# A change to a kernel

A Trainium2 kernel in raw Bass. Each change is traced through the code before it is run; then its result is given, and at the end why.

## The inputs

From the reference program:

~~~python
kernel_name = 'mk_vit_tower_d1_tok_img768_r4_924ded'
~~~

The reference program's inputs, by name, type and shape:

~~~text
x: float32 [8, 3, 128, 128]
L0_tok_gamma: float32 [3840]
L0_tok_beta: float32 [3840]
L0_tok_W: float32 [3840, 192]
L0_tok_b: float32 [192]
L0_attn_W_in: float32 [902, 192]
L0_attn_conv_w: float32 [512, 1, 4]
L0_attn_conv_b: float32 [512]
L0_attn_dt_bias: float32 [6]
L0_attn_A_log: float32 [6]
L0_attn_D_param: float32 [6]
L0_attn_norm_w: float32 [384]
L0_attn_W_out: float32 [192, 384]
L0_ffn_Ws: float32 [192, 9]
L0_ffn_bs: float32 [9]
L0_ffn_W1: float32 [9, 192, 768]
L0_ffn_b1: float32 [9, 768]
L0_ffn_W2: float32 [9, 768, 192]
L0_ffn_b2: float32 [9, 192]
~~~

## The kernel

This version passes the check below. Lines that stand in the diff are not repeated here, as marked.

~~~python
import concourse.bass as bass
from concourse import mybir
# ... lines 3 to 8 stand in the diff
P = 128
TOKENS, D = 512, 192
TILES = TOKENS // P
IMGS, SEQ = 8, 64
PATCH, CH = 16, 3
SHIFTS = 5
FEATS = PATCH * PATCH * CH * SHIFTS
EXT = PATCH + 2
KT = 8
DH = D // 2
DI, DS, NH, HD = 384, 64, 6, 64
NC4 = (DI + 2 * DS) // P
TAPS = 4
# ... lines 22 to 34 stand in the diff
V_CB = V_CW + NC4 * TAPS
V_DTB = V_CB + NC4
V_ALOG = V_DTB + NH
V_DPAR = V_ALOG + NH
# ... lines 39 to 46 stand in the diff
            return ctx.enter_context(nc.sbuf_tensor(name, shape, dt))
        def sem(name):
            return ctx.enter_context(nc.semaphore(name))
        cst = sb("cst", [P, C_N])
        vec = sb("vec", [P, V_N])
        win = sb("win", [DH, 2, 2 * DI + 2 * DS + NH])
# ... lines 53 to 59 stand in the diff
        place = [0]
        def view(*dims):
            n = 1
            for d in dims:
                n *= d
            a = arena[:, place[0]:place[0] + n]
            place[0] += n
            if len(dims) == 2:
                a = a.rearrange("p (a b) -> p a b", b=dims[1])
            if len(dims) == 3:
                a = a.rearrange("p (a b c) -> p a b c", b=dims[1], c=dims[2])
            return a
        wtok = view(KT, SHIFTS, D)
        xT = view(KT, TOKENS)
        wc = view(KT, D + 1)
        xT2 = view(2, TOKENS)
        place[0] = 0
        acc = view(NC4, TOKENS)
        xs = view(DI // P, TOKENS)
        Bt = view(TOKENS)
        Ct = view(TOKENS)
        zs = view(TILES, DI)
        segr = view(2, NH, P)
        E = view(2, NH, P)
        x_tm = view(TILES, DI)
        xdt = view(TILES, DI)
        xD = view(TILES, DI)
# ... lines 87 to 92 stand in the diff
        uT = sb("uT", [DH, 2, TOKENS])
        yzT = sb("yzT", [P, TILES, DI])
        coefT = sb("coefT", [NE, TOKENS])
        mv = sb("mv", [P, TILES, 2])
        bns = sb("bns", [P, TILES, 6])
        bna = sb("bna", [P, TILES, 2])
        var = sb("var", [P, TILES])
        rs_i = sb("rs_i", [P, TILES], I32)
        rs_y = sb("rs_y", [P, TILES])
        rs_t = sb("rs_t", [P, TILES])
        nmr = sb("nmr", [P, TILES])
        dtx = sb("dtx", [P, TILES, NH])
        dta = sb("dta", [P, TILES, NH])
        dt = sb("dt", [P, TILES, NH])
        adt = sb("adt", [P, TILES, NH])
        ea = sb("ea", [P, NH])
        ss = sb("ss", [P, TILES])
        sq = sb("sq", [P, DI])
        lg = sb("lg", [P, TILES, NE])
        ex = sb("ex", [P, TILES, NE])
        oh = sb("oh", [P, TILES, NE])
# ... lines 114 to 131 stand in the diff
        s_xbc, s_z, s_cv0, s_cv, s_xs = (sem(n) for n in ("s_xbc", "s_z", "s_cv0", "s_cv", "s_xs"))
        s_dtx, s_sp, s_ea, s_zs, s_adt = (sem(n) for n in ("s_dtx", "s_sp", "s_ea", "s_zs", "s_adt"))
        s_segr, s_seg, s_E, s_gt, s_gtm = (sem(n) for n in ("s_segr", "s_seg", "s_E", "s_gt", "s_gtm"))
        s_xt, s_xtm, s_xD, s_xdt, s_M = (sem(n) for n in ("s_xt", "s_xtm", "s_xD", "s_xdt", "s_M"))
# ... lines 136 to 141 stand in the diff
        @block.sync
        def _(sp):
            sp.dma_start(vec[:], vec_d).then_inc(s_vec, 16)
            for t in range(KT):
                sp.dma_start(wtok[:, t], wtok_d[t]).then_inc(s_wt[t], 16)
            sp.dma_start(win[:], win_d).then_inc(s_win, 16)
# ... lines 148 to 158 stand in the diff
        def _(pool):
            pool.memset(ones[:], 1.0).then_inc(s_ones, 1)
            pool.wait_ge(s_vec, 16)
            pool.wait_ge(s_wout, 16)
            for c in range(DI // P):
                pool.tensor_scalar(wout[:, c], wout[:, c], vec[:, V_NW + c:V_NW + c + 1], None,
                                   ALU.mult).then_inc(s_wo, 1)
            pool.wait_ge(s_cst, 16)
            for i in range(TILES):
                pool.wait_ge(s_adt, 1)
                if i >= 2:
                    pool.wait_ge(s_seg, i - 1)
                a = adt[:, i, :].unsqueeze(2).to_broadcast([P, NH, P])
                c = cum.unsqueeze(1).to_broadcast([P, NH, P])
                pool.tensor_tensor(segr[:, i % 2], c, a, ALU.mult).then_inc(s_segr, 1)
            for i in range(TILES):
                pool.wait_ge(s_xtm, i + 1)
                dpar = vec[:, V_DPAR:V_DPAR + NH].unsqueeze(2).to_broadcast([P, NH, HD])
# ... lines 177 to 182 stand in the diff
            def link(ins):
                done[0] += 1
                ins.then_inc(c_act, 1)
                act.wait_ge(c_act, done[0])
            act.dma_start(cst[:], const_d).then_inc(s_cst, 16)
            for g in range(KT // 2):
                act.dma_start(xT[:, 2 * g:2 * g + 2], xT_d[:, 2 * g:2 * g + 2]).then_inc(s_x[g], 16)
            for t in range(KT):
                act.wait_ge(s_x[t // 2], 16)
                if t >= 2:
                    act.wait_ge(s_sqd, t - 1)
                act.activation(xT2[:, t % 2], xT[:, t], ACT.Square).then_inc(s_sq, 1)
            act.wait_ge(s_vec, 16)
            act.activation(ea[:], vec[:, V_ALOG:V_ALOG + NH], ACT.Exp).then_inc(s_ea, 1)
            act.wait_ge(s_ut, 2)
            act.activation(uT[:, 0], ps[0:DH, 5], ACT.Copy).then_inc(s_utc, 1)
            for n in range(NC4):
                c = (n + 3) % NC4
                act.wait_ge(s_xbc, n + 1)
                act.activation(acc[:, c], ps[:, c], ACT.Identity,
                               bias=vec[:, V_CB + c:V_CB + c + 1],
                               scale=vec[:, V_CW + c * TAPS + TAPS - 1:V_CW + c * TAPS + TAPS]).then_inc(s_cv0, 1)
            act.wait_ge(s_dtx, 1)
            link(act.activation(dta[:], dtx[:], ACT.Abs))
            link(act.activation(dta[:], dta[:], ACT.Exp, scale=-1.0))
            act.activation(dta[:], dta[:], ACT.Ln, bias=1.0).then_inc(s_sp, 1)
            for i in range(TILES):
                act.activation(zs[:, i], ps[:, 4 + i, 0:DI], ACT.Silu).then_inc(s_zs, 1)
            for n in range(NC4):
                c = (n + 3) % NC4
                act.wait_ge(s_cv, n + 1)
                if c == 3:
                    act.activation(Bt[0:DS, :], acc[0:DS, c], ACT.Silu).then_inc(s_xs, 1)
                    act.activation(Ct[0:DS, :], acc[DS:P, c], ACT.Silu).then_inc(s_xs, 1)
                else:
                    act.activation(xs[:, c], acc[:, c], ACT.Silu).then_inc(s_xs, 1)
            def decay(i):
                act.wait_ge(s_seg, i + 1)
                if i >= 2:
                    act.wait_ge(s_y, i - 1)
                b = 4 + 2 * (i % 2)
                act.activation(E[:, i % 2].rearrange("p (g h) l -> p g (h l)", g=2), ps[:, b:b + 2, 0:DI],
                               ACT.Exp).then_inc(s_E, 1)
            decay(0)
            decay(1)
            for i in range(TILES):
                act.wait_ge(s_xt, i + 1)
                act.activation(x_tm[:, i], ps[:, XB[i], 0:DI], ACT.Copy).then_inc(s_xtm, 1)
            decay(2)
            decay(3)
            for i in range(TILES):
                act.wait_ge(s_yz, i + 1)
                if i:
                    act.wait_ge(s_ss, i)
                act.activation(sq[:], x_tm[:, i], ACT.Square, accum_out=ss[:, i:i + 1]).then_inc(s_ss, 1)
                act.wait_ge(s_yt, i + 1)
                act.activation(yzT[:, i], ps[:, 4 + i, 0:DI], ACT.Copy).then_inc(s_ytc, 1)
            act.wait_ge(s_u2t, 2)
            act.activation(uT[:, 0], ps[0:DH, 4], ACT.Copy).then_inc(s_u2c, 1)
            act.wait_ge(s_lgs, 1)
# ... lines 243 to 256 stand in the diff
            def link(ins):
                done[0] += 1
                ins.then_inc(c_dve, 1)
                dve.wait_ge(c_dve, done[0])
            def rsqrt(v, y):
                link(dve.tensor_scalar(rs_i[:], v.bitcast(I32), 1, None, ALU.logical_shift_right))
                link(dve.tensor_scalar(y.bitcast(I32), rs_i[:], -1.0, float(MAGIC), ALU.mult, ALU.add))
                for _ in range(3):
                    link(dve.tensor_tensor(rs_t[:], y, y, ALU.mult))
                    link(dve.tensor_tensor(rs_t[:], rs_t[:], v, ALU.mult))
                    link(dve.tensor_scalar(rs_t[:], rs_t[:], -0.5, 1.5, ALU.mult, ALU.add))
                    link(dve.tensor_tensor(y, y, rs_t[:], ALU.mult))
            def layernorm():
                for i in range(TILES):
                    link(dve.bn_stats(bns[:, i], h[:, i]))
                for i in range(TILES):
                    link(dve.bn_aggr(bna[:, i], bns[:, i]))
                link(dve.tensor_scalar(var[:], bna[:, :, 1], EPS, None, ALU.add))
                rsqrt(var[:], rs_y[:])
                link(dve.scalar_tensor_tensor(nmr[:], bna[:, :, 0], -1.0, rs_y[:], ALU.mult, ALU.mult))
            dve.wait_ge(s_cst, 16)
            dve.tensor_copy(wc[:, :, D], cst[:, C_MULT:C_MULT + KT]).then_inc(s_mult, 1)
            dve.wait_ge(s_vec, 16)
            for t in range(KT):
                dve.wait_ge(s_wt[t], 16)
                for s in range(SHIFTS):
                    g = vec[:, V_GAMMA + s * KT + t:V_GAMMA + s * KT + t + 1]
                    if s == 0:
                        link(dve.tensor_scalar(wc[:, t, 0:D], wtok[:, t, s], g, None, ALU.mult))
                    elif s < SHIFTS - 1:
                        link(dve.scalar_tensor_tensor(wc[:, t, 0:D], wtok[:, t, s], g, wc[:, t, 0:D], ALU.mult, ALU.add))
                    else:
                        dve.scalar_tensor_tensor(wc[:, t, 0:D], wtok[:, t, s], g, wc[:, t, 0:D],
                                                 ALU.mult, ALU.add).then_inc(s_wc, 1)
            dve.wait_ge(s_tok, 1)
            link(dve.tensor_copy(csc[:, 0:D], ps[:, 4, 0:D]))
            link(dve.tensor_tensor(csc[:, D:2 * D], ps[:, 4, D:2 * D], vec[:, V_TOKB:V_TOKB + D], ALU.add))
            link(dve.tensor_scalar(mv[:], ps[:, 0:TILES, D:D + 2], 1.0 / FEATS, None, ALU.mult))
            link(dve.tensor_tensor(var[:], mv[:, :, 0], mv[:, :, 0], ALU.mult))
            link(dve.tensor_tensor(var[:], mv[:, :, 1], var[:], ALU.subtract))
            link(dve.tensor_scalar(var[:], var[:], 0.0, EPS, ALU.max, ALU.add))
            rsqrt(var[:], rs_y[:])
            link(dve.scalar_tensor_tensor(nmr[:], mv[:, :, 0], -1.0, rs_y[:], ALU.mult, ALU.mult))
            for i in range(TILES):
                link(dve.scalar_tensor_tensor(h[:, i], csc[:, 0:D], nmr[:, i:i + 1], csc[:, D:2 * D], ALU.mult, ALU.add))
                link(dve.scalar_tensor_tensor(h[:, i], ps[:, i, 0:D], rs_y[:, i:i + 1], h[:, i], ALU.mult, ALU.add))
            layernorm()
            for i in range(TILES):
                dve.tensor_scalar(u[:, i], h[:, i], rs_y[:, i:i + 1], nmr[:, i:i + 1],
                                  ALU.mult, ALU.add).then_inc(s_u, 1)
            dve.wait_ge(s_ut, 2)
            dve.tensor_copy(uT[:, 1], ps[0:DH, 6]).then_inc(s_utc, 1)
            dve.wait_ge(s_z, TILES)
            dtb = vec[:, V_DTB:V_DTB + NH].unsqueeze(1).to_broadcast([P, TILES, NH])
            dve.tensor_tensor(dtx[:], ps[:, 4:8, DI:DI + NH], dtb, ALU.add).then_inc(s_dtx, 1)
            dve.wait_ge(s_sp, 1)
            dve.wait_ge(s_ea, 1)
            link(dve.scalar_tensor_tensor(dt[:], dtx[:], 0.0, dta[:], ALU.max, ALU.add))
            eab = ea[:].unsqueeze(1).to_broadcast([P, TILES, NH])
            dve.scalar_tensor_tensor(adt[:], dt[:], -1.0, eab, ALU.mult, ALU.mult).then_inc(s_adt, 1)
            for n in range(NC4):
                c = (n + 3) % NC4
                dve.wait_ge(s_cv0, n + 1)
                for k in range(1, TAPS):
                    w = vec[:, V_CW + c * TAPS + TAPS - 1 - k:V_CW + c * TAPS + TAPS - k]
                    a3 = acc[:, c].rearrange("p (b l) -> p b l", l=SEQ)[:, :, k:]
                    p3 = ps[:, c].rearrange("p (b l) -> p b l", l=SEQ)[:, :, 0:SEQ - k]
                    ins = dve.scalar_tensor_tensor(a3, p3, w, a3, ALU.mult, ALU.add)
                    if k < TAPS - 1:
                        link(ins)
                    else:
                        ins.then_inc(s_cv, 1)
            dve.wait_ge(s_gt, 1)
            cumb = cum.unsqueeze(1).to_broadcast([P, TILES, P])
            link(dve.tensor_tensor(GTm[:], ps[:, 3].rearrange("p (t l) -> p t l", l=P), cumb, ALU.mult))
            def mix(i):
                dve.wait_ge(s_E, i + 1)
                g = GTm[:, i].unsqueeze(1).to_broadcast([P, NH, P])
                dve.tensor_tensor(E[:, i % 2], E[:, i % 2], g, ALU.mult).then_inc(s_M, 1)
                dve.wait_ge(s_xtm, i + 1)
                x3 = x_tm[:, i].rearrange("p (h d) -> p h d", d=HD)
                o3 = xdt[:, i].rearrange("p (h d) -> p h d", d=HD)
                dve.tensor_tensor(o3, x3, dt[:, i].unsqueeze(2).to_broadcast([P, NH, HD]), ALU.mult).then_inc(s_xdt, 1)
            def gate(i):
                dve.wait_ge(s_y, i + 1)
                dve.wait_ge(s_xD, i + 1)
                link(dve.tensor_tensor(xD[:, i], ps[:, YB[i], 0:DI], xD[:, i], ALU.add))
                dve.wait_ge(s_zs, TILES)
                dve.tensor_tensor(x_tm[:, i], xD[:, i], zs[:, i], ALU.mult).then_inc(s_yz, 1)
            mix(0)
            mix(1)
            gate(0)
            mix(2)
            gate(1)
            mix(3)
            gate(2)
            gate(3)
            dve.wait_ge(s_ss, TILES)
            link(dve.tensor_scalar(var[:], ss[:], 1.0 / DI, EPS, ALU.mult, ALU.add))
            rsqrt(var[:], rs_y[:])
            for i in range(TILES):
                dve.wait_ge(s_o, i + 1)
                link(dve.scalar_tensor_tensor(h[:, i], ps[:, YB[i], 0:D], rs_y[:, i:i + 1], h[:, i], ALU.mult, ALU.add))
            layernorm()
            for i in range(TILES):
                dve.tensor_scalar(u[:, i], h[:, i], rs_y[:, i:i + 1], nmr[:, i:i + 1],
                                  ALU.mult, ALU.add).then_inc(s_u2, 1)
            dve.wait_ge(s_u2t, 2)
            dve.tensor_copy(uT[:, 1], ps[0:DH, 5]).then_inc(s_u2c, 1)
            dve.wait_ge(s_lg, 1)
            bsb = vec[:, V_BS:V_BS + NE].unsqueeze(1).to_broadcast([P, TILES, NE])
            iob = iota.unsqueeze(1).to_broadcast([P, TILES, NE])
            def wide(a):
                return a.unsqueeze(2).to_broadcast([P, TILES, NE])
            link(dve.tensor_tensor(lg[:], ps[:, 6, 0:TILES * NE].rearrange("p (t e) -> p t e", e=NE), bsb, ALU.add))
            link(dve.tensor_reduce(m4[:], lg[:], AX.X, ALU.max))
            dve.tensor_tensor(lg[:], lg[:], wide(m4[:]), ALU.subtract).then_inc(s_lgs, 1)
            dve.wait_ge(s_lgs, 1)
            link(dve.tensor_scalar(oh[:], lg[:], 0.0, -float(NE), ALU.is_equal, ALU.mult))
# ... lines 376 to 397 stand in the diff
            pe.wait_ge(s_ones, 1)
            pe.wait_ge(s_vec, 16)
            pe.wait_ge(s_mult, 1)
            for t in range(KT):
                pe.wait_ge(s_wt[t], 16)
                for s in range(SHIFTS):
                    b = vec[:, V_BETA + s * KT + t:V_BETA + s * KT + t + 1].to_broadcast([P, P])
                    mm(ps[:, 4, D:2 * D], b, wtok[:, t, s], start=(t == 0 and s == 0),
                       stop=(t == KT - 1 and s == SHIFTS - 1), skip_group_check=True)
                pe.wait_ge(s_wc, t + 1)
                mm(ps[:, 4, 0:D], ones[:], wc[:, t, 0:D], start=False, stop=(t == KT - 1), skip_group_check=True)
                pe.wait_ge(s_x[t // 2], 16)
                for i in range(TILES):
                    mm(ps[:, i, 0:D + 1], xT[:, t, i * P:(i + 1) * P], wc[:, t], start=(t == 0),
                       stop=(t == KT - 1), skip_group_check=True)
                pe.wait_ge(s_sq, t + 1)
                for i in range(TILES):
                    last = mm(ps[:, i, D + 1:D + 2], xT2[:, t % 2, i * P:(i + 1) * P], wc[:, t, D:D + 1],
                              start=False, stop=(t == KT - 1), skip_group_check=True)
                last.then_inc(s_sqd, 1)
                if t == KT - 1:
                    mm(ps[:, 7, 0:1], ones[:, :], ones[:, 0:1], start=True, stop=True).then_inc(s_tok, 1)
            def turn(src, produced, banks, turned):
                for i in range(TILES):
                    pe.wait_ge(produced, i + 1)
                    for k in range(2):
                        last = pe.transpose(ps[0:DH, banks[k], i * P:(i + 1) * P],
                                            src[:, i, k * DH:(k + 1) * DH], ident)
                last.then_inc(turned, 2)
            pe.wait_ge(s_cst, 16)
            turn(u, s_u, (5, 6), s_ut)
            pe.wait_ge(s_utc, 2)
            pe.wait_ge(s_win, 16)
            for n in range(NC4):
                c = (n + 3) % NC4
                for k in range(2):
                    last = mm(ps[:, c], win[:, k, XC0 + c * P:XC0 + (c + 1) * P], uT[:, k],
                              start=(k == 0), stop=(k == 1))
                last.then_inc(s_xbc, 1)
            for i in range(TILES):
                for k in range(2):
                    last = mm(ps[:, 4 + i, 0:XC0], uT[:, k, i * P:(i + 1) * P], win[:, k, 0:XC0],
                              start=(k == 0), stop=(k == 1))
                last.then_inc(s_z, 1)
            def segments(i):
                pe.wait_ge(s_segr, i + 1)
                pe.wait_ge(s_zs, TILES)
                if i >= 2:
                    pe.wait_ge(s_E, i - 1)
                for g in range(2):
                    last = mm(ps[:, 4 + 2 * (i % 2) + g, 0:DI], strict,
                              segr[:, i % 2, 3 * g:3 * g + 3].rearrange("p h l -> p (h l)"), start=True, stop=True)
                last.then_inc(s_seg, 1)
            def ssd(i):
                pe.wait_ge(s_M, i + 1)
                pe.wait_ge(s_xdt, i + 1)
                pe.wait_ge(s_xtm, TILES)
                for n in range(NH):
                    last = mm(ps[:, YB[i], n * HD:(n + 1) * HD], E[:, i % 2, n], xdt[:, i, n * HD:(n + 1) * HD],
                              start=True, stop=True)
                last.then_inc(s_y, 1)
            def turn_y(i):
                pe.wait_ge(s_yz, i + 1)
                pe.wait_ge(s_E, 3 if i < 2 else 4)
                for c in range(DI // P):
                    last = pe.transpose(ps[:, 4 + i, c * P:(c + 1) * P], x_tm[:, i, c * P:(c + 1) * P], ident)
                last.then_inc(s_yt, 1)
            pe.wait_ge(s_xs, 2)
            for i in range(TILES):
                r = slice(i * P, (i + 1) * P)
                last = mm(ps[:, 3, r], Bt[0:DS, r], Ct[0:DS, r], start=True, stop=True)
            last.then_inc(s_gt, 1)
            segments(0)
            segments(1)
            pe.wait_ge(s_xs, NC4 + 1)
            for i in range(TILES):
                if i == 3:
                    pe.wait_ge(s_xtm, 1)
                for c in range(DI // P):
                    last = pe.transpose(ps[:, XB[i], c * P:(c + 1) * P], xs[:, c, i * P:(i + 1) * P], ident)
                last.then_inc(s_xt, 1)
            ssd(0)
            segments(2)
            ssd(1)
            segments(3)
            turn_y(0)
            ssd(2)
            turn_y(1)
            ssd(3)
            turn_y(2)
            turn_y(3)
            pe.wait_ge(s_wo, DI // P)
            for i in range(TILES):
                pe.wait_ge(s_ytc, i + 1)
                for c in range(DI // P):
                    last = mm(ps[:, YB[i], 0:D], yzT[:, i, c * P:(c + 1) * P], wout[:, c],
                              start=(c == 0), stop=(c == DI // P - 1))
                last.then_inc(s_o, 1)
            turn(u, s_u2, (4, 5), s_u2t)
            pe.wait_ge(s_u2c, 2)
            pe.wait_ge(s_small, 32)
            for i in range(TILES):
                for k in range(2):
# ... lines 501 to 534 stand in the diff
    from concourse.bass_utils import run_bass_kernel_spmd
    a = {k: np.asarray(v) for k, v in inputs.items()}
    def wrap(rows):
        full = np.zeros((KT * P,) + rows.shape[1:], rows.dtype)
        full[:rows.shape[0]] = rows
        return np.moveaxis(full.reshape((KT, P) + rows.shape[1:]), 1, 0)
    xp = np.pad(a["x"], ((0, 0), (0, 0), (1, 1), (1, 1)))
    n = a["x"].shape[2] // PATCH
    cut = np.stack([xp[:, :, PATCH * i:PATCH * i + EXT, PATCH * j:PATCH * j + EXT]
                    for i in range(n) for j in range(n)], 1)
    xT = wrap(cut.transpose(3, 2, 4, 0, 1).reshape(EXT * CH * EXT, TOKENS))
    offset = [(1, 1), (1, 0), (1, 2), (0, 1), (2, 1)]
    def spread(v):
        v = v.reshape((PATCH, PATCH, SHIFTS, CH) + v.shape[1:])
        out = np.zeros((SHIFTS, EXT, CH, EXT) + v.shape[4:], v.dtype)
        for s, (r, c) in enumerate(offset):
            out[s, r:r + PATCH, :, c:c + PATCH] = np.swapaxes(v[:, :, s], 1, 2)
        out = np.moveaxis(out, 0, 3)
        return wrap(out.reshape((EXT * CH * EXT, SHIFTS) + v.shape[4:]))
    wtok = np.ascontiguousarray(spread(a["L0_tok_W"]).swapaxes(0, 1))
    gamma = spread(a["L0_tok_gamma"]).transpose(0, 2, 1).reshape(P, SHIFTS * KT)
    beta = spread(a["L0_tok_beta"]).transpose(0, 2, 1).reshape(P, SHIFTS * KT)
    def rows(v):
        return np.broadcast_to(v.reshape(1, -1), (P, v.size))
    def cols(v):
        v = v.reshape(-1, P, v.size // v.shape[0])
        return v.transpose(1, 0, 2).reshape(P, -1)
# ... lines 562 to 568 stand in the diff
    win = win.reshape(2, DH, -1).transpose(1, 0, 2)
    wout = a["L0_attn_W_out"].T.reshape(DI // P, P, D).transpose(1, 0, 2)
    ws = a["L0_ffn_Ws"].reshape(2, DH, NE).transpose(1, 0, 2)
    w1 = a["L0_ffn_W1"].reshape(NE, 2, DH, FF).transpose(0, 2, 1, 3)
    w2 = a["L0_ffn_W2"].reshape(NE, FC, P, D).transpose(0, 2, 1, 3)
    k, m = np.arange(P)[:, None], np.arange(P)[None, :]
    same = k // SEQ == m // SEQ
    seen = np.zeros((EXT, CH, EXT), np.float32)
# ... lines 577 to 589 stand in the diff
    return r.results[0]["out"].reshape(IMGS, SEQ, D)
~~~

## The check

Each version is built for the chip and then run in the instruction-level simulator with its race detector on. The run must end, and the outputs must be finite and agree with the reference within bounds. A version can fail by a data race, a semaphore race, a deadlock, NaN or inf, wrong values, a read of memory that it has not written, or a refusal by the build. The simulator fills memory that was never written with NaN and refuses most reads of bytes that still belong to an earlier tile. The race detector takes semaphore waits and drains, with what follows from them, as order. Queue order serves between TensorE's matmuls and transposes, except in the row-tile case below; on another engine it does not order a compute instruction's write after an earlier compute instruction's read, whatever the distance. It also counts as data races, when nothing orders them, two engines on one PSUM bank and 32-partition quadrant, reads included; two matmuls from different row tiles of one tiling mode into one bank and quadrant; and two Pool instructions in which different Q7 cores both read or both write the same 16 partitions, the cores being counted from each operand's start partition. A wait on an engine's compute instruction covers its earlier compute instructions. Most reads of SBUF or PSUM bytes last written under another tensor's name are refused, padding included.

## Change 1, to the kernel above

~~~diff
--- before.py
+++ after.py
@@ -3,6 +3,7 @@
 from contextlib import ExitStack
 FP32 = mybir.dt.float32
 I32 = mybir.dt.int32
+U32 = mybir.dt.uint32
 ALU = mybir.AluOpType
 ACT = mybir.ActivationFunctionType
 AX = mybir.AxisListType
@@ -22,13 +23,19 @@
 XB = (0, 1, 2, 0)
 YB = (3, 1, 2, 0)
 NE, FF = 9, 768
+NR = NE - 1
+FH = FF // 2
+SLOTS = (TOKENS + NR * (P - 1)) // P
 FC = FF // P
 EPS = 1e-5
 MAGIC = 0x5F3759DF
 C_ID, C_STRICT, C_CUM = 0, P, 2 * P
 C_MULT = 3 * P
 C_IOTA = C_MULT + KT
-C_N = C_IOTA + NE
+C_BEFORE = C_IOTA + 16
+C_LANE = C_BEFORE + P
+C_TOK = C_LANE + P
+C_N = C_TOK + TILES
 V_GAMMA, V_BETA = 0, SHIFTS * KT
 V_TOKB = 2 * SHIFTS * KT
 V_CW = V_TOKB + D
@@ -39,8 +46,8 @@
 V_NW = V_DPAR + NH
 V_BS = V_NW + DI // P
 V_B1 = V_BS + NE
-V_N = V_B1 + NE * FC
-def vit_tower(nc, xT_d, wtok_d, const_d, vec_d, win_d, wout_d, ws_d, b2_d, w1_d, w2_d, out_d):
+V_N = V_B1 + FC
+def vit_tower(nc, xT_d, wtok_d, const_d, vec_d, win_d, wout_d, ws_d, b2_d, b1_d, w1_d, w2_d, rows_d, sorted_d, out_d):
     ctx = ExitStack()
     with ctx:
         def sb(name, shape, dt=FP32):
@@ -53,7 +60,7 @@
         wout = sb("wout", [P, DI // P, D])
         ws = sb("ws", [DH, 2, NE])
         b2 = sb("b2", [NE, D])
-        w1 = sb("w1", [DH, NE, 2, FF])
+        w1 = sb("w1", [DH + 1, NE, 2, FF])
         w2 = sb("w2", [P, NE, FC, D])
         ones = sb("ones", [P, P])
         arena = sb("arena", [P, 14352])
@@ -87,6 +94,13 @@
         GTm = view(TILES, P)
         place[0] = 0
         hT = view(FC, TOKENS)
+        xg = view(2, D)
+        xgT = view(2, 2, P)
+        hid = view(2, FF)
+        hidT = view(2, FF)
+        y_s = view(2, D)
+        y_t = view(TILES, D)
+        pos1 = view(TILES, P)
         csc = sb("csc", [P, 2 * D])
         h = sb("h", [P, TILES, D])
         u = sb("u", [P, TILES, D])
@@ -114,18 +128,36 @@
         coef = sb("coef", [P, TILES, NE])
         m4 = sb("m4", [P, TILES])
         p4 = sb("p4", [P, TILES])
+        gate_sel = sb("gate_sel", [P, TILES])
+        cnt = sb("cnt", [P, 2, TILES, NR])
+        tot = sb("tot", [P, NR])
+        more = sb("more", [P, NR, TILES])
+        need = sb("need", [P, NR])
+        end = sb("end", [P, NR])
+        base = sb("base", [P, TILES, NR])
+        slot = sb("slot", [P, TILES])
+        slot_u = sb("slot_u", [P, TILES], U32)
+        s_hi = sb("s_hi", [P, TILES], I32)
+        s_lo = sb("s_lo", [P, TILES], I32)
+        f_hi = sb("f_hi", [P, TILES])
+        f_lo = sb("f_lo", [P, TILES])
+        tile1 = sb("tile1", [P, TILES, SLOTS])
+        tok_u = sb("tok_u", [P, SLOTS], U32)
+        past = sb("past", [P, SLOTS, NR])
+        who = sb("who", [P, SLOTS])
+        who_i = sb("who_i", [P, SLOTS], I32)
         s4 = sb("s4", [P, TILES])
         ps = ctx.enter_context(nc.psum_tensor("ps", [P, 8, 512], FP32))
         ident = cst[:, C_ID:C_ID + P]
         strict = cst[:, C_STRICT:C_STRICT + P]
         cum = cst[:, C_CUM:C_CUM + P]
         iota = cst[:, C_IOTA:C_IOTA + NE]
+        before = cst[:, C_BEFORE:C_BEFORE + P]
         XC0 = DI + NH
         s_cst, s_vec, s_win, s_wout, s_small = (sem(n) for n in ("s_cst", "s_vec", "s_win", "s_wout", "s_small"))
         s_x = [sem(f"s_x{i}") for i in range(4)]
         s_wt = [sem(f"s_wt{t}") for t in range(KT)]
-        s_w1 = [sem(f"s_w1_{e}") for e in range(NE)]
-        s_w2 = [sem(f"s_w2_{e}") for e in range(NE)]
+        s_w1, s_w2, s_wr = sem("s_w1"), sem("s_w2"), sem("s_wr")
         s_ones, s_wc, s_mult, s_sq = sem("s_ones"), sem("s_wc"), sem("s_mult"), sem("s_sq")
         s_sqd, s_tok = sem("s_sqd"), sem("s_tok")
         s_u, s_ut, s_utc = sem("s_u"), sem("s_ut"), sem("s_utc")
@@ -136,6 +168,14 @@
         s_y, s_yz, s_ss, s_yt, s_ytc, s_o = (sem(n) for n in ("s_y", "s_yz", "s_ss", "s_yt", "s_ytc", "s_o"))
         s_wo, s_u2, s_u2t, s_u2c, s_lg = (sem(n) for n in ("s_wo", "s_u2", "s_u2t", "s_u2c", "s_lg"))
         s_lgs, s_ex, s_coef, s_ct, s_ctc = (sem(n) for n in ("s_lgs", "s_ex", "s_coef", "s_ct", "s_ctc"))
+        s_rows, s_oh, s_rank, s_where, s_tok1, s_idx, s_who = (sem(n) for n in (
+            "s_rows", "s_oh", "s_rank", "s_where", "s_tok1", "s_idx", "s_who"))
+        s_xg = [sem("s_xg0"), sem("s_xg1")]
+        s_one, s_g, s_gc, s_l1, s_hg, s_ht, s_htd, s_hta = (sem(n) for n in (
+            "s_one", "s_g", "s_gc", "s_l1", "s_hg", "s_ht", "s_htd", "s_hta"))
+        s_l2, s_ys = sem("s_l2"), sem("s_ys")
+        s_yw = [sem("s_yw0"), sem("s_yw1")]
+        s_yt2 = [sem(f"s_yt2_{i}") for i in range(TILES)]
         s_b2o, s_hid, s_gel, s_eo, s_acc, s_out = (sem(n) for n in ("s_b2o", "s_hid", "s_gel", "s_eo", "s_acc", "s_out"))
         c_dve, c_act, c_pool = sem("c_dve"), sem("c_act"), sem("c_pool")
         block = ctx.enter_context(nc.Block())
@@ -148,11 +188,19 @@
             sp.dma_start(wout[:], wout_d).then_inc(s_wout, 16)
             sp.dma_start(ws[:], ws_d).then_inc(s_small, 16)
             sp.dma_start(b2[:], b2_d).then_inc(s_small, 16)
-            for e in range(NE):
-                sp.dma_start(w1[:, e], w1_d[e]).then_inc(s_w1[e], 16)
-                sp.dma_start(w2[:, e], w2_d[e]).then_inc(s_w2[e], 16)
-            for i in range(TILES):
-                sp.wait_ge(s_acc, TILES * (NE + 1) - TILES + i + 1)
+            sp.dma_start(w1[0:DH, 0], w1_d[0]).then_inc(s_w1, 16)
+            sp.dma_start(w2[:, 0], w2_d[0]).then_inc(s_w2, 16)
+            sp.dma_start(w1[DH:DH + 1, :, 1, :], b1_d).then_inc(s_wr, 16)
+            for e in range(1, NE):
+                sp.dma_start(w1[0:DH, e], w1_d[e]).then_inc(s_wr, 16)
+                sp.dma_start(w2[:, e], w2_d[e]).then_inc(s_wr, 16)
+            sp.wait_ge(s_u2, TILES)
+            sp.dma_start(rows_d.rearrange("(i p) d -> p i d", p=P), u[:]).then_inc(s_rows, 16)
+            for j in range(SLOTS):
+                sp.wait_ge(s_ys, j + 1)
+                sp.dma_start(sorted_d[j * P:(j + 1) * P, :], y_s[:, j % 2]).then_inc(s_yw[j % 2], 16)
+            for i in range(TILES):
+                sp.wait_ge(s_acc, TILES + i + 1)
                 sp.dma_start(out_d[i * P:(i + 1) * P, :], h[:, i]).then_inc(s_out, 16)
             sp.wait_ge(s_out, 16 * TILES)
         @block.gpsimd
@@ -177,6 +225,18 @@
                 x3 = x_tm[:, i].rearrange("p (h d) -> p h d", d=HD)
                 o3 = xD[:, i].rearrange("p (h d) -> p h d", d=HD)
                 pool.tensor_tensor(o3, x3, dpar, ALU.mult).then_inc(s_xD, 1)
+            pool.wait_ge(s_rows, 16)
+            pool.wait_ge(s_idx, 1)
+            for j in range(SLOTS):
+                if j >= 2:
+                    pool.wait_ge(s_g, j - 1)
+                pool.indirect_dma_start(xg[:, j % 2], None, rows_d,
+                                        bass.IndirectOffsetOnAxis(ap=tok_u[:, j:j + 1], axis=0)).then_inc(s_xg[j % 2], 16)
+            pool.wait_ge(s_yw[0], 16 * ((SLOTS + 1) // 2))
+            pool.wait_ge(s_yw[1], 16 * (SLOTS // 2))
+            for i in range(TILES):
+                pool.indirect_dma_start(y_t[:, i], None, sorted_d,
+                                        bass.IndirectOffsetOnAxis(ap=slot_u[:, i:i + 1], axis=0)).then_inc(s_yt2[i], 16)
         @block.scalar
         def _(act):
             done = [0]
@@ -243,14 +303,25 @@
             act.activation(ex[:], lg[:], ACT.Exp).then_inc(s_ex, 1)
             act.wait_ge(s_ct, 1)
             act.activation(coefT[:], ps[0:NE, 7], ACT.Copy).then_inc(s_ctc, 1)
-            for e in range(NE):
-                for f in range(FC):
-                    n = e * FC + f
-                    act.wait_ge(s_hid, n + 1)
-                    if e >= 1 and f == 0:
-                        act.wait_ge(s_eo, TILES * e)
-                    act.activation(hT[:, f], ps[:, n % 2], ACT.Gelu,
-                                   bias=vec[:, V_B1 + n:V_B1 + n + 1]).then_inc(s_gel, 1)
+            for f in range(FC):
+                act.wait_ge(s_hid, f + 1)
+                act.activation(hT[:, f], ps[:, f % 2], ACT.Gelu, bias=vec[:, V_B1 + f:V_B1 + f + 1]).then_inc(s_gel, 1)
+            def hidden(j):
+                act.wait_ge(s_l1, j + 1)
+                if j >= 2:
+                    act.wait_ge(s_ht, j - 1)
+                act.activation(hid[:, j % 2].rearrange("p (g f) -> p g f", g=2),
+                               ps[:, 2 * (j % 2):2 * (j % 2) + 2, 0:FH], ACT.Gelu).then_inc(s_hg, 1)
+            def hidden_half(j):
+                act.wait_ge(s_ht, j + 1)
+                if j >= 2:
+                    act.wait_ge(s_l2, j - 1)
+                act.activation(hidT[:, j % 2, FH:FF], ps[:, 5, 0:FH], ACT.Copy).then_inc(s_hta, 1)
+            hidden(0)
+            for j in range(1, SLOTS):
+                hidden(j)
+                hidden_half(j - 1)
+            hidden_half(SLOTS - 1)
         @block.vector
         def _(dve):
             done = [0]
@@ -376,22 +447,85 @@
             link(dve.tensor_tensor(oh[:], oh[:], iob, ALU.add))
             link(dve.tensor_reduce(m4[:], oh[:], AX.X, ALU.min))
             link(dve.tensor_scalar(m4[:], m4[:], float(NE), None, ALU.add))
-            link(dve.tensor_tensor(oh[:], iob, wide(m4[:]), ALU.is_equal))
+            dve.tensor_tensor(oh[:], iob, wide(m4[:]), ALU.is_equal).then_inc(s_oh, 1)
+            dve.wait_ge(s_rank, 1)
+            link(dve.tensor_copy(cnt[:], ps[:, 6, 0:2 * TILES * NR].rearrange("p (a t e) -> p a t e", a=2, e=NR)))
+            link(dve.tensor_reduce(tot[:], cnt[:, 1].rearrange("p t e -> p e t"), AX.X, ALU.add))
+            totb = tot[:].unsqueeze(2).to_broadcast([P, NR, TILES])
+            full = iota[:, 0:TILES].unsqueeze(1).to_broadcast([P, NR, TILES])
+            link(dve.tensor_scalar(tot[:], tot[:], 1.0 / P, None, ALU.mult))
+            link(dve.tensor_tensor(more[:], totb, full, ALU.is_gt))
+            link(dve.tensor_reduce(need[:], more[:], AX.X, ALU.add))
+            link(dve.tensor_tensor_scan(end[:], ones[:, 0:NR], need[:], 0.0, ALU.mult, ALU.add))
+            link(dve.tensor_tensor(base[:, 0], end[:], need[:], ALU.subtract))
+            link(dve.tensor_scalar(base[:, 0], base[:, 0], float(P), None, ALU.mult))
+            for i in range(1, TILES):
+                link(dve.tensor_tensor(base[:, i], base[:, i - 1], cnt[:, 1, i - 1], ALU.add))
+            link(dve.tensor_tensor(base[:], base[:], cnt[:, 0], ALU.add))
+            link(dve.tensor_tensor(base[:], base[:], oh[:, :, 1:NE], ALU.mult))
+            link(dve.tensor_reduce(slot[:], base[:], AX.X, ALU.add))
+            link(dve.tensor_copy(slot_u[:], slot[:]))
+            link(dve.tensor_scalar(s_hi[:], slot_u[:].bitcast(I32), 7, None, ALU.arith_shift_right))
+            link(dve.tensor_scalar(s_lo[:], slot_u[:].bitcast(I32), P - 1, None, ALU.bitwise_and))
+            link(dve.tensor_copy(f_lo[:], s_lo[:]))
+            link(dve.scalar_tensor_tensor(f_hi[:], oh[:, :, 0], float(SLOTS + 1), s_hi[:], ALU.mult, ALU.add))
+            io_s = cst[:, C_IOTA:C_IOTA + SLOTS].unsqueeze(1).to_broadcast([P, TILES, SLOTS])
+            link(dve.tensor_tensor(tile1[:], io_s, f_hi[:].unsqueeze(2).to_broadcast([P, TILES, SLOTS]), ALU.is_equal))
+            for i in range(TILES):
+                link(dve.tensor_scalar(tile1[:, i], tile1[:, i], cst[:, C_TOK + i:C_TOK + i + 1], None, ALU.mult))
+            for i in range(TILES):
+                dve.tensor_scalar(pos1[:, i], cst[:, C_LANE:C_LANE + P], f_lo[:, i:i + 1], None,
+                                  ALU.is_equal).then_inc(s_where, 1)
+            dve.wait_ge(s_tok1, 1)
+            dve.tensor_copy(tok_u[:], ps[:, 6, 128:128 + SLOTS]).then_inc(s_idx, 1)
+            io_n = cst[:, C_IOTA:C_IOTA + SLOTS].unsqueeze(2).to_broadcast([P, SLOTS, NR])
+            link(dve.tensor_tensor(past[:], io_n, end[:].unsqueeze(1).to_broadcast([P, SLOTS, NR]), ALU.is_ge))
+            link(dve.tensor_reduce(who[:], past[:], AX.X, ALU.add))
+            dve.tensor_scalar(who_i[:], who[:], 1.0, float(NR), ALU.add, ALU.min).then_inc(s_who, 1)
             dve.wait_ge(s_ex, 1)
             link(dve.tensor_reduce(s4[:], ex[:], AX.X, ALU.add))
             link(dve.reciprocal(p4[:], s4[:]))
             link(dve.tensor_tensor(coef[:], oh[:], wide(p4[:]), ALU.mult))
             link(dve.tensor_scalar(s4[:], p4[:], -1.0, 1.0, ALU.mult, ALU.add))
             dve.tensor_tensor(coef[:, :, 0], coef[:, :, 0], s4[:], ALU.add).then_inc(s_coef, 1)
+            link(dve.tensor_tensor(gate_sel[:], p4[:], oh[:, :, 0], ALU.mult))
+            link(dve.tensor_tensor(gate_sel[:], p4[:], gate_sel[:], ALU.subtract))
+            for i in range(TILES):
+                dve.wait_ge(s_eo, i + 1)
+                link(dve.scalar_tensor_tensor(h[:, i], ps[:, 2 + i, 0:D], coef[:, i, 0:1], h[:, i],
+                                              ALU.mult, ALU.add))
             for i in range(TILES):
                 dve.wait_ge(s_b2o, i + 1)
-                dve.tensor_tensor(h[:, i], h[:, i], ps[:, 2 + i % 2, 0:D], ALU.add).then_inc(s_acc, 1)
-            for e in range(NE):
-                for i in range(TILES):
-                    dve.wait_ge(s_eo, TILES * e + i + 1)
-                    dve.wait_ge(s_acc, TILES * e + i + 1)
-                    dve.scalar_tensor_tensor(h[:, i], ps[:, 2 + i, 0:D], coef[:, i, e:e + 1], h[:, i],
-                                             ALU.mult, ALU.add).then_inc(s_acc, 1)
+                dve.tensor_tensor(h[:, i], h[:, i], ps[:, i % 2, 0:D], ALU.add).then_inc(s_acc, 1)
+            def gathered(j):
+                dve.wait_ge(s_g, j + 1)
+                if j >= 2:
+                    dve.wait_ge(s_l1, j - 1)
+                dve.tensor_copy(xgT[0:DH, j % 2], ps[0:DH, 7, 0:2 * P].rearrange("p (k t) -> p k t", k=2)).then_inc(s_gc, 1)
+            def hidden_half(j):
+                dve.wait_ge(s_ht, j + 1)
+                if j >= 2:
+                    dve.wait_ge(s_l2, j - 1)
+                dve.tensor_copy(hidT[:, j % 2, 0:FH], ps[:, 4, 0:FH]).then_inc(s_htd, 1)
+            def result(j):
+                dve.wait_ge(s_l2, j + 1)
+                if j >= 2:
+                    dve.wait_ge(s_yw[j % 2], 16 * (j // 2))
+                dve.tensor_copy(y_s[:, j % 2], ps[:, 6, 0:D]).then_inc(s_ys, 1)
+            dve.tensor_copy(xgT[DH:DH + 1, :, 1], ones[DH:DH + 1].unsqueeze(1).to_broadcast([1, 2, P])).then_inc(s_one, 1)
+            gathered(0)
+            for j in range(SLOTS + 2):
+                if j + 1 < SLOTS:
+                    gathered(j + 1)
+                if 1 <= j <= SLOTS:
+                    hidden_half(j - 1)
+                if j >= 2:
+                    result(j - 2)
+            for i in range(TILES):
+                dve.wait_ge(s_yt2[i], 16)
+                dve.wait_ge(s_acc, TILES)
+                dve.scalar_tensor_tensor(h[:, i], y_t[:, i], gate_sel[:, i:i + 1], h[:, i],
+                                         ALU.mult, ALU.add).then_inc(s_acc, 1)
         @block.tensor
         def _(pe):
             mm = pe.matmul
@@ -501,34 +635,91 @@
                     last = mm(ps[:, 6, i * NE:(i + 1) * NE], uT[:, k, i * P:(i + 1) * P], ws[:, k],
                               start=(k == 0), stop=(k == 1))
             last.then_inc(s_lg, 1)
+            pe.wait_ge(s_w1, 16)
+            def hidden0(f):
+                if f >= 2:
+                    pe.wait_ge(s_gel, f - 1)
+                for k in range(2):
+                    last = mm(ps[:, f % 2], w1[0:DH, 0, k, f * P:(f + 1) * P], uT[:, k], start=(k == 0), stop=(k == 1))
+                last.then_inc(s_hid, 1)
+            hidden0(0)
+            hidden0(1)
+            pe.wait_ge(s_oh, 1)
+            mm(ps[:, 6, 0:TILES * NR], before, oh[:, :, 1:NE], start=True, stop=True)
+            mm(ps[:, 6, TILES * NR:2 * TILES * NR], ones[:], oh[:, :, 1:NE], start=True, stop=True).then_inc(s_rank, 1)
+            for f in range(2, FC):
+                hidden0(f)
+            pe.wait_ge(s_where, TILES)
+            for i in range(TILES):
+                last = mm(ps[:, 6, 128:128 + SLOTS], pos1[:, i], tile1[:, i], start=(i == 0), stop=(i == TILES - 1))
+            last.then_inc(s_tok1, 1)
             pe.wait_ge(s_coef, 1)
             for i in range(TILES):
                 last = pe.transpose(ps[0:NE, 7, i * P:(i + 1) * P], coef[:, i], ident)
             last.then_inc(s_ct, 1)
+            pe.wait_ge(s_w2, 16)
+            for i in range(TILES):
+                for f in range(FC):
+                    if i == 0:
+                        pe.wait_ge(s_gel, f + 1)
+                    last = mm(ps[:, 2 + i, 0:D], hT[:, f, i * P:(i + 1) * P], w2[:, 0, f],
+                              start=(f == 0), stop=(f == FC - 1))
+                last.then_inc(s_eo, 1)
             pe.wait_ge(s_ctc, 1)
+            pe.wait_ge(s_gel, FC)
             for i in range(TILES):
                 if i >= 2:
                     pe.wait_ge(s_acc, i - 1)
-                mm(ps[:, 2 + i % 2, 0:D], coefT[:, i * P:(i + 1) * P], b2[:], start=True, stop=True).then_inc(s_b2o, 1)
-            for e in range(NE):
-                pe.wait_ge(s_w1[e], 16)
+                mm(ps[:, i % 2, 0:D], coefT[:, i * P:(i + 1) * P], b2[:], start=True, stop=True).then_inc(s_b2o, 1)
+            def turn_rows(j):
+                pe.wait_ge(s_xg[j % 2], 16 * (j // 2 + 1))
+                if j:
+                    pe.wait_ge(s_gc, j)
+                for k in range(2):
+                    last = pe.transpose(ps[0:DH, 7, k * P:(k + 1) * P], xg[:, j % 2, k * DH:(k + 1) * DH], ident)
+                last.then_inc(s_g, 1)
+            def hidden(j):
+                e = pe.value_load(who_i[0:1, j:j + 1], min_val=1, max_val=NR)
+                pe.wait_ge(s_gc, j + 1)
+                if j >= 2:
+                    pe.wait_ge(s_hg, j - 1)
+                for g in range(2):
+                    for k in range(2):
+                        last = mm(ps[:, 2 * (j % 2) + g, 0:FH], xgT[0:DH + k, j % 2, k],
+                                  w1[0:DH + k, bass.ds(e, 1), k, g * FH:(g + 1) * FH], start=(k == 0), stop=(k == 1))
+                last.then_inc(s_l1, 1)
+            def turn_hidden(j):
+                pe.wait_ge(s_hg, j + 1)
+                if j:
+                    pe.wait_ge(s_htd, j)
+                    pe.wait_ge(s_hta, j)
                 for f in range(FC):
-                    n = e * FC + f
-                    if n >= 2:
-                        pe.wait_ge(s_gel, n - 1)
-                    for k in range(2):
-                        last = mm(ps[:, n % 2], w1[:, e, k, f * P:(f + 1) * P], uT[:, k],
-                                  start=(k == 0), stop=(k == 1))
-                    last.then_inc(s_hid, 1)
-                pe.wait_ge(s_w2[e], 16)
-                for i in range(TILES):
-                    pe.wait_ge(s_acc, TILES * e + i + 1 if e else TILES)
-                    for f in range(FC):
-                        if i == 0:
-                            pe.wait_ge(s_gel, e * FC + f + 1)
-                        last = mm(ps[:, 2 + i, 0:D], hT[:, f, i * P:(i + 1) * P], w2[:, e, f],
-                                  start=(f == 0), stop=(f == FC - 1))
-                    last.then_inc(s_eo, 1)
+                    last = pe.transpose(ps[:, 4 + f // 3, f % 3 * P:(f % 3 + 1) * P], hid[:, j % 2, f * P:(f + 1) * P], ident)
+                last.then_inc(s_ht, 1)
+            def down(j):
+                e = pe.value_load(who_i[0:1, j:j + 1], min_val=1, max_val=NR)
+                pe.wait_ge(s_htd, j + 1)
+                pe.wait_ge(s_hta, j + 1)
+                if j:
+                    pe.wait_ge(s_ys, j)
+                for f in range(FC):
+                    last = mm(ps[:, 6, 0:D], hidT[:, j % 2, f * P:(f + 1) * P], w2[:, bass.ds(e, 1), f],
+                              start=(f == 0), stop=(f == FC - 1))
+                last.then_inc(s_l2, 1)
+            pe.wait_ge(s_who, 1)
+            pe.wait_ge(s_wr, 16 * (2 * NR + 1))
+            pe.wait_ge(s_one, 1)
+            pe.wait_ge(s_acc, TILES)
+            turn_rows(0)
+            for j in range(SLOTS + 2):
+                if j + 1 < SLOTS:
+                    turn_rows(j + 1)
+                if j < SLOTS:
+                    hidden(j)
+                if 1 <= j <= SLOTS:
+                    turn_hidden(j - 1)
+                if j >= 2:
+                    down(j - 2)
 def kernel(**inputs):
     import numpy as np
     import concourse.bacc as bacc
@@ -562,7 +753,7 @@
     vec = np.concatenate([gamma, beta, rows(a["L0_tok_b"]),
                           cols(a["L0_attn_conv_w"].reshape(-1, TAPS)), cols(a["L0_attn_conv_b"]),
                           rows(a["L0_attn_dt_bias"]), rows(a["L0_attn_A_log"]), rows(a["L0_attn_D_param"]),
-                          cols(a["L0_attn_norm_w"]), rows(a["L0_ffn_bs"]), cols(a["L0_ffn_b1"].reshape(-1))], 1)
+                          cols(a["L0_attn_norm_w"]), rows(a["L0_ffn_bs"]), cols(a["L0_ffn_b1"][0])], 1)
     w_in = a["L0_attn_W_in"].T
     z_end, xbc_end = DI, DI + DI + 2 * DS
     win = np.concatenate([w_in[:, :z_end], w_in[:, xbc_end:], w_in[:, z_end:xbc_end]], 1)
@@ -577,13 +768,17 @@
     for r, c in offset:
         seen[r:r + PATCH, :, c:c + PATCH] += 1
     const = np.concatenate([k == m, same & (k > m), same & (k <= m), wrap(seen.reshape(-1)),
-                            np.broadcast_to(np.arange(NE), (P, NE))], 1).astype(np.float32)
-    data = dict(xT=xT, wtok=wtok, const=const, vec=vec, win=win, wout=wout, ws=ws, b2=a["L0_ffn_b2"], w1=w1, w2=w2)
+                            np.broadcast_to(np.arange(16), (P, 16)), k < m,
+                            np.broadcast_to(m, (P, P)), k + P * np.arange(TILES)[None, :]], 1).astype(np.float32)
+    data = dict(xT=xT, wtok=wtok, const=const, vec=vec, win=win, wout=wout, ws=ws, b2=a["L0_ffn_b2"],
+                b1=a["L0_ffn_b1"].reshape(1, NE, FF), w1=w1, w2=w2)
     nc = bacc.Bacc("TRN2", target_bir_lowering=False, num_devices=1)
     arrays, args = {}, []
     for name, v in data.items():
         arrays[name + "_dram"] = np.ascontiguousarray(v)
         args.append(nc.dram_tensor(name + "_dram", v.shape, mybir.dt.from_np(v.dtype), kind="ExternalInput").ap())
+    args.append(nc.dram_tensor("expert_rows", (TOKENS, D), FP32, kind="Internal").ap())
+    args.append(nc.dram_tensor("sorted_results", (SLOTS * P, D), FP32, kind="Internal").ap())
     args.append(nc.dram_tensor("out", (TOKENS, D), FP32, kind="ExternalOutput").ap())
     vit_tower(nc, *args)
     r = run_bass_kernel_spmd(nc, [arrays], core_ids=[0])
~~~

### Trace

1. Hunks in diff order.
 - Constants: U32, NR = 8, FH = 384, SLOTS = (512 + 8·127)//128 = 1528//128 = 11. `cst` gains a 16-wide iota, `before`, lane and token columns; `vec` keeps only expert 0's `b1`.
 - Tensors: `w1` grows to 97 partitions. The arena's last group gains `xg, xgT, hid, hidT, y_s, y_t, pos1`. Small routing tensors are new.
 - Semaphores: `s_w1` and `s_w2` become single, and `s_wr`, `s_rows`, `s_oh`, `s_rank` through `s_yt2` are added.
 - SP: loads expert 0, the bias row and the other experts, stores `u` to `rows_d`, the 11 result tiles and the output.
 - Pool: 11 indirect gathers into `xg`, then 4 into `y_t`.
 - ACT: after the `coefT` copy, 6 Gelus for expert 0, then per-slot `hidden` and `hidden_half`.
 - DVE: ranks, slots, token indices, `who_i`, coefficients, accumulation and the per-slot copies.
 - PE: expert 0 interleaved with routing, then the slot pipeline over banks 0 to 7.
 - Host: constants, `b1` data and two internal DRAM tensors.

2. Space. The last arena group is hT 3072, xg 384, xgT 512, hid 1536, hidT 1536, y_s 384, y_t 768, pos1 512, which is 8704 words of 14352. The large tensors are w1 55296 bytes, w2 41472 and arena 57408; the rest brings the total to about 194 KB. The Trainium skill's SBUF page leaves about 208 KiB (212992 bytes) per partition usable, so it fits with a wide margin.

3. Routing arithmetic. `before` is `k < m`, so the first matmul on bank 6 counts earlier tokens of the tile, and the second, with `ones`, gives tile totals. `tot` is scaled by 1/128 and compared with 0 to 3, so a count of 129 gives need 2 and a count of 0 gives 0. The scan gives inclusive ends, and `end - need` times 128 gives bases. Expert 0 tokens get `f_hi` = 12, outside 0 to 10, so they add nothing to the index matmul. Unfilled lanes get index 0, a valid row. The values look right.

4. Bank 6 in routing. Does PE overwrite the logits while DVE reads them? `pe.wait_ge(s_oh, 1)` comes after DVE's linked logit read. The index matmul follows `pe.wait_ge(s_where, TILES)`, and those increments come after the linked `cnt` copy. The order holds.

5. Next is the progress of PE and ACT around expert 0, run by hand. In the old PE order the coefficient transposes and `last.then_inc(s_ct, 1)` came before every hidden matmul. In the new order PE runs
 `hidden0(0)`, `hidden0(1)`, `pe.wait_ge(s_oh, 1)`, the two rank matmuls, `for f in range(2, FC): hidden0(f)`, the `s_where` wait and index matmuls, `pe.wait_ge(s_coef, 1)`, and only then the transposes with `last.then_inc(s_ct, 1)`.
 ACT keeps its old head: Exp with `s_ex`, then `act.wait_ge(s_ct, 1)`, the `coefT` copy, and then the Gelu loop.

6. Semaphore values, trip by trip.
 - f = 0 and f = 1: no wait on `s_gel`; `s_hid` becomes 2.
 - DVE raises `s_lgs`, then `s_oh`. PE raises `s_rank` to 1. ACT finishes Exp, raises `s_ex` to 1, and stops at `act.wait_ge(s_ct, 1)` with `s_ct` = 0.
 - f = 2: `pe.wait_ge(s_gel, f - 1)` asks for `s_gel` >= 1. The first Gelu lies behind ACT's `s_ct` wait, so `s_gel` = 0.
 - DVE continues through `s_where` = 4 and stops at `dve.wait_ge(s_tok1, 1)`, whose increment lies on PE behind the `hidden0` loop.

7. Can anything else break that cycle? Does another increment of `s_ct` exist? The only one is on the coefficient transposes, after the loop on PE. Does another increment of `s_gel` exist? The only one is on the Gelu with `hT[:, f]`, after ACT's wait. Both waits are in the instruction streams of their engines, and each sequencer follows its own program counter. No reorder on TensorE helps: the skill's reorder window pulls only LDWEIGHTS ahead of matmuls, and the transposes are themselves matmuls. They also wait on `s_coef`, which DVE raises after `s_tok1`. The cycle PE → `s_gel` → ACT → `s_ct` → PE is closed on every schedule.

8. Remaining places, briefly. SP's `rows_d` store waits on `s_u2` = 4 and is independent of the stall. The Pool gathers need `s_idx`, which DVE raises after `s_tok1`, so Pool stalls too. The slot pipeline, with `who_i` loaded through `value_load` and two indirect gather stages, is never reached. Semaphore reuse such as `s_xg[j % 2]` at 16·(j//2 + 1) is moot: gather j waits for `s_g` >= j − 1, which orders the two transfers of one parity.

9. Could the build refuse first? The rank matmuls pass `oh[:, :, 1:NE]` as a [128, 4, 8] moving operand for a 32-column output, and `w1[0:DH + k, bass.ds(e, 1), k, ...]` has a register offset. Both are at most 512 columns with the partition step in dim 0. `xgT[DH:DH + 1]` and the bias row start at partition 96, a quadrant boundary. The Trainium skill does not say how the builder matches a three-dimensional moving operand with a two-dimensional output; nothing printed shows a refusal.

10. Weighing. Race and value questions met before the stall close by waits, and a build refusal is only an open possibility. The stall is certain once the program starts: PE waits for the first Gelu while ACT waits for coefficient transposes that PE issues later. The forecast is a deadlock.

Verdict before the run: it deadlocks (chance of passing: 2 in 100).

### Result

The version deadlocked.

~~~text
DeadlockException: Deadlock detected!
simulate(): machine quiescent with 62 timeline(s) still parked — deadlock:
  core 0 I-1286: parked on SemWait { wait: SyncWait { sync_type: semaphore, id: 192, ant_name: Some("s_gel"), wait_mode: sem_ge_imm, wait_value: Some(1), wait_reg: None }, receive_overhead_ns: 29 }
  core 0 I-147: parked on SemWait { wait: SyncWait { sync_type: semaphore, id: 170, ant_name: Some("s_idx"), wait_mode: sem_ge_imm, wait_value: Some(1), wait_reg: None }, receive_overhead_ns: 8 }
  core 0 I-304: parked on SemWait { wait: SyncWait { sync_type: semaphore, id: 163, ant_name: Some("s_ct"), wait_mode: sem_ge_imm, wait_value: Some(1), wait_reg: None }, receive_overhead_ns: 8 }
[cut]
~~~

## Trying a fix

Steps 5 to 7 found it: I-1286 is PE's `s_gel` >= 1, I-304 ACT's `s_ct` >= 1, and I-147, on `s_idx`, only follows; the cut hides other waiters. A repair must let the Gelus run before ACT's coefficient wait, keeping PE's new order.

~~~diff
--- before.py
+++ after.py
@@ -302,9 +302,9 @@
             act.wait_ge(s_lgs, 1)
             act.activation(ex[:], lg[:], ACT.Exp).then_inc(s_ex, 1)
-            act.wait_ge(s_ct, 1)
-            act.activation(coefT[:], ps[0:NE, 7], ACT.Copy).then_inc(s_ctc, 1)
             for f in range(FC):
                 act.wait_ge(s_hid, f + 1)
                 act.activation(hT[:, f], ps[:, f % 2], ACT.Gelu, bias=vec[:, V_B1 + f:V_B1 + f + 1]).then_inc(s_gel, 1)
+            act.wait_ge(s_ct, 1)
+            act.activation(coefT[:], ps[0:NE, 7], ACT.Copy).then_inc(s_ctc, 1)
             def hidden(j):
                 act.wait_ge(s_l1, j + 1)
~~~

The six Gelus now need only `s_hid`, so PE reaches the index matmuls and the coefficient transposes, and ACT copies `coefT` before PE's `s_ctc` wait. Bank 7 is not rewritten before that copy. No space or count changes. The risk is the slot pipeline, which has not yet run; its waits, traced over two-slot reuse and the tail, close without a cycle, though `value_load` and the indirect gathers remain untried. Chance of passing: 83 in 100.

The patched version passed the check.

The run confirms the forecast: the build, the slot pipeline, `value_load` and both gather stages passed the check; the patched version was not run on a chip. The patch cures the fault and gives up nothing of the change, since PE waits for `s_gel` >= FC before it uses `coefT`. Mending PE instead would mean moving the transposes ahead of `hidden0(2)`, after the rank matmuls, and either moving the `s_where` wait and the index matmuls ahead with them or moving DVE's coefficient lines ahead of its `s_tok1` wait.

## Why change 1 failed

The deciding rule is that a wait holds back everything behind it in its own engine's stream. It follows from the code and the Trainium skill's overview, where each engine has its own instruction stream and meets the others only through semaphores. Before the change, ACT's order was the same, but PE issued the transposes that raise `s_ct` before every hidden matmul. A chip would hang too (not run).

The trace in hindsight. The forecast of a deadlock was right. Steps 5 to 7 decided it, and they hold. Step 9's open doubt, whether the builder takes the three-dimensional moving operand and the `bass.ds(e, 1)` operands, is settled: the failing version was built and simulated, and the patched version passed. Step 2's total of about 194 KB was not added up on the page, and the margin makes that harmless. Step 8 left the slot pipeline mostly untraced; the patched version ran it without a fault.

To carry over. When a change moves a producer later in one engine's stream, list every wait that the other engines run before the increments the first now needs, and follow all these streams by hand to the first blocking trip.
